# A change to a kernel

A Trainium2 kernel in raw Bass. Each change is traced through the code before it is run; then its result is given, and at the end why.

## The inputs

From the reference program:

~~~python
kernel_name = 'mk_xattn_ffn_d1_seqx_r4_2b3bef'
~~~

The reference program's inputs, by name, type and shape:

~~~text
x: float32 [8, 512, 512]
ctx_2048: float32 [8, 1601, 512]
L0_xattn_wq: float32 [512, 512]
L0_xattn_bq: float32 [512]
L0_xattn_wkv: float32 [1024, 512]
L0_xattn_bkv: float32 [1024]
L0_xattn_wp: float32 [512, 512]
L0_xattn_bp: float32 [512]
L0_ffn_w_gate: float32 [512, 8]
L0_ffn_wi_0: float32 [8, 512, 256]
L0_ffn_wi_1: float32 [8, 512, 256]
L0_ffn_wo: float32 [8, 256, 512]
~~~

## The kernel

This version passes the check below. Parts that the changes do not touch are left out, as marked.

~~~python
import itertools
from contextlib import ExitStack, contextmanager
import concourse.bass as bass
from concourse import mybir
F32 = mybir.dt.float32
F16 = mybir.dt.float16
BF16 = mybir.dt.bfloat16
I32 = mybir.dt.int32
U32 = mybir.dt.uint32
ALU = mybir.AluOpType
ACT = mybir.ActivationFunctionType
AX = mybir.AxisListType
P = 128
B, N, C = 8, 512, 512
M = 1601
H, DH = 16, 32
E, TOPK, FF = 8, 2, 256
# ... lines 18 to 24 left out
WSCALE = 64.0
# ... lines 26 to 29 left out
def phase(nc):
    with ExitStack() as held:
        sems = []
        def sem(name):
            sems.append(held.enter_context(nc.semaphore(name)))
            return sems[-1]
        with nc.Block() as block:
            yield block, sem
        for s in sems:
            nc.gpsimd.sem_clear(s)
        nc.all_engine_barrier()
class Steps:
    def __init__(self, eng, sem):
        self.eng, self.sem, self.n = eng, sem, 0
# ... lines 44 to 47 left out
def sbuf(nc, held, name, shape, dt):
    return held.enter_context(nc.sbuf_tensor(name, shape, dt))
def banks(nc, held, names, dt=F32):
    n = 512 if dt == F32 else 1024
    return [held.enter_context(nc.psum_tensor(x, [P, n], dt)) for x in names]
# ... lines 53 to 62 left out
        def _(pool):
            pool.memset(k["ones"][:, :], 1.0).then_inc(filled, 1)
            pool.wait_ge(filled, 1)
            pool.affine_select(out=k["id32"][:, :], in_=k["ones"][:, :], compare_op=ALU.is_equal, fill=0.0,
                               base=0, pattern=[[-1, P]], channel_multiplier=1).then_inc(cut, 1)
        @block.vector
        def _(dve):
            dve.wait_ge(cut, 1)
            dve.tensor_copy(k["id16"][:, :], k["id32"][:, :])
            dve.tensor_copy(k["idb"][:, :], k["id32"][:, :])
    return k
def quantize_weight(nc, k, tag, w, w_t, s_row=None, s_col=None):
    with ExitStack() as held, phase(nc) as (block, sem):
# ... lines 76 to 84 left out
        loaded, step, quantized, spread, turned, rowed = (
            sem(x) for x in ("w_loaded", "w_step", "w_quantized", "w_spread", "w_turned", "w_rowed"))
        @block.sync
        def _(sp):
            sp.dma_start(w_n[:, :, :], w.rearrange("(t p) c -> p t c", p=P)).then_inc(loaded, 16)
# ... lines 90 to 113 left out
        def _(pe):
            pe.wait_ge(spread, 1)
            for t in range(CC):
                last = pe.matmul(ps_s[:, t * P:(t + 1) * P], k["ones"][:, :], diag[:, t, :], start=True, stop=True)
            last.then_inc(rowed, 1)
            pe.wait_ge(quantized, 1)
            for half in range(2):
                for c in range(2 * half, 2 * half + 2):
                    for t in range(CC):
                        at = (c % 2) * C + t * P
                        last = pe.transpose(ps_t[half][:, at:at + P], w_q[:, t, c * P:(c + 1) * P], k["idb"][:, :])
                last.then_inc(turned, 1)
def split_kv_weight(nc, wkv_t, wkv):
    with ExitStack() as held, phase(nc) as (block, sem):
        raw = sbuf(nc, held, "kv_raw", [P, CC, 2 * C], F32)
        loaded, high = sem("kv_loaded"), sem("kv_high")
        @block.sync
        def _(sp):
            for c in range(CC):
                sp.dma_start(raw[:, c, :], wkv_t[c * P:(c + 1) * P, :]).then_inc(loaded, 16)
        @block.vector
        def _(dve):
            dve.wait_ge(loaded, 16 * CC)
            for c in range(CC):
                dve.tensor_scalar(wkv[:, 0, c, :], raw[:, c, :], WSCALE, None, ALU.mult).then_inc(high, 1)
            for c in range(CC):
                dve.wait_ge(high, c + 1)
                dve.scalar_tensor_tensor(out=wkv[:, 1, c, :], in0=raw[:, c, :], scalar=WSCALE,
                                         in1=wkv[:, 0, c, :], op0=ALU.mult, op1=ALU.subtract)
# ... lines 143 to 145 left out
    done(dve.scalar_tensor_tensor(out=tmp, in0=var, scalar=EPS, in1=tmp, op0=ALU.add, op1=ALU.mult))
    done(dve.tensor_scalar(tmp, tmp, -0.5, 1.5, ALU.mult, ALU.add))
    done(dve.tensor_tensor(rstd, rstd, tmp, ALU.mult))
ROUNDS = 4
# ... lines 150 to 165 left out
TT = B * N // P
TILES = 72
# ... lines 168 to 173 left out
    kind, _, r = job
# ... lines 175 to 193 left out
        self.table = {}
# ... lines 195 to 255 left out
        self.work, self.bank, self.turn, self.finish = {}, {}, {}, {}
# ... lines 257 to 288 left out
def attention_pass(nc, k, t):
    plan = Plan()
    with phase(nc) as (block, sem):
# ... lines 292 to 305 left out
        xn_out = [sem(f"a_xn_out{n}") for n in range(2)]
# ... lines 307 to 320 left out
        def context_low(eng, b, n):
# ... lines 322 to 325 left out
            eng.tensor_tensor(t["ctx"][:, 1, c, a:e], t["ctx_raw"][p % NRAW][:, 0:e - a], t["ctx"][:, 0, c, a:e],
                              ALU.subtract).then_inc(ctx_split, 1)
        @block.sync
        def _(sp):
# ... lines 330 to 353 left out
            for s in range(FIRST, END):
                for b, _ in plan.at("q_load", s):
# ... lines 356 to 358 left out
                    sp.dma_start(t["xm"][:, :, :],
                                 t["x"][b * N:(b + 1) * N, :].rearrange("(t p) c -> p t c", p=P)).then_inc(q_in, 16)
# ... lines 361 to 371 left out
                for b, _ in plan.at("sx_load", s):
# ... lines 373 to 375 left out
                    sp.dma_start(t["sx_row"][:, :],
                                 t["sx"][b * N:(b + 1) * N][None, :].to_broadcast([P, N])).then_inc(sx_in, 16)
                for b, kb in plan.at("q_store", s):
# ... lines 379 to 382 left out
                    sp.dma_start(t["q_full"][kb, :, b * N:(b + 1) * N], t["xm"][:, kb, :]).then_inc(q_out[i % 2], 16)
# ... lines 384 to 388 left out
                for b, m in plan.at("x2_store", s):
                    sp.wait_ge(x2_ready, b * QT + m + 1)
                    sp.dma_start(token_rows(t["x2"], b, m), t["o_full"][b % 2][:, m, :]).then_inc(x2_out[m], 16)
                for b, m in plan.at("xn_store", s):
# ... lines 393 to 399 stand in the diff
        def _(pe):
            def do_scores(s):
                v, j, g = s // SLOTS, s % SLOTS // GROUPS, s % GROUPS
# ... lines 403 to 540 left out
        def _(act):
            def exponentials(s):
# ... lines 543 to 548 left out
                act.activation(t["p"][s % NP][0:r, 0:len(tiles) * N], t["ps_s"][s % 2][0:r, 0:len(tiles) * N],
                               ACT.Exp, scale=float(DH) ** -0.5 / WSCALE).then_inc(shifted, 1)
# ... lines 551 to 573 left out
            def context_high(b, n):
# ... lines 575 to 580 left out
                act.copy(t["ctx"][:, 0, c, a:e], t["ctx_raw"][p % NRAW][:, 0:e - a]).then_inc(ctx_high, 1)
            for s in range(FIRST, END):
# ... lines 583 to 603 left out
                for b, m in plan.at("q_turned", s):
# ... lines 605 to 608 left out
                    act.copy(t["xq_t"][:, :, m * P:(m + 1) * P],
                             bank(job)[:, :].bitcast(BF16)[:, 0:C].rearrange("p (c n) -> p c n", c=CC)).then_inc(freed(job), 1)
# ... lines 611 to 624 left out
                for b, m in plan.at("turned", s):
# ... lines 626 to 630 left out
                    act.copy(t["oq_t"][:, :, :],
                             bank(job)[:, :].bitcast(BF16)[:, 0:C].rearrange("p (c n) -> p c n", c=CC)).then_inc(freed(job), 1)
# ... lines 633 to 637 left out
                for b, m in plan.at("high", s):
                    i = b * QT + m
                    act.wait_ge(centred, i + 1)
                    if i >= 2:
                        act.wait_ge(xn_out[i % 2], 16 * (i // 2))
# ... lines 643 to 645 left out
                for b, m in plan.at("xn_copy", s):
# ... lines 647 to 649 left out
                    if i >= 2:
                        wait_matmuls(act, ("gate", (i - 2) // QT, (i - 2) % QT))
# ... lines 652 to 654 left out
        def _(dve):
            done = Steps(dve, dve_step)
            def low_probabilities(s):
# ... lines 658 to 662 left out
                high = full.bitcast(BF16).rearrange("p (n two) -> p n two", two=2)[:, :, 1]
# ... lines 664 to 775 left out
                    dve.scalar_tensor_tensor(out=t["xn_parts"][i % 2][:, 1, :], in0=t["o_full"][b % 2][:, m, :],
                                             scalar=t["rstd"][:, m:m + 1], in1=t["xn_parts"][i % 2][:, 0, :],
                                             op0=ALU.mult, op1=ALU.subtract).then_inc(xn_low, 1)
# ... lines 779 to 847 left out
        sb = lambda name, shape, dt=F32: sbuf(nc, held, "a_" + name, shape, dt)
# ... lines 849 to 861 left out
        t["xn_parts"] = [sb(f"xn_parts{n}", [P, 2, C], F16) for n in range(2)]
# ... lines 863 to 874 left out
def judge_range(nc, k, t):
    with ExitStack() as held, phase(nc) as (block, sem):
        sb = lambda name, shape: sbuf(nc, held, "j_" + name, shape, F32)
# ... lines 878 to 898 left out
        def _(pe):
            pe.wait_ge(ready, 1)
            pe.matmul(ps[0:1, 0:1], fit[:, :], k["ones"][:, 0:1], start=True, stop=True).then_inc(summed, 1)
def attention_with_maximum(nc, k, t):
    ROUNDS = [range(0, 8), range(8, KT)]
    with ExitStack() as held:
        sb = lambda name, shape: sbuf(nc, held, "g_" + name, shape, F32)
# ... lines 906 to 920 left out
        with nc.Fori(0, B) as b, nc.Fori(0, NBLK) as kb, phase(nc) as (block, sem):
# ... lines 922 to 929 left out
            def _(sp):
                sp.dma_start(ctx[:, :, :], t["ctx_t"][bass.ds(b, 1), :, :].rearrange("a (c p) n -> p (a c) n", p=P)).then_inc(loaded, 16)
                for n in range(2):
                    sp.dma_start(w[:, n, :, :], t["wkv_t"][:, bass.ds(kb * P + n * C, P)].rearrange("(c p) f -> p c f", p=P)).then_inc(loaded, 16)
                with nc.allow_non_contiguous_dma(reason="one bias for each partition"):
                    sp.dma_start(bk[:, :], t["bkv"][bass.ds(kb * P, P)].rearrange("(p a) -> p a", a=1)).then_inc(loaded, 16)
                sp.dma_start(bv[:, :], t["bkv"][bass.ds(kb * P + C, P)][None, :].to_broadcast([P, P])).then_inc(loaded, 16)
                with nc.allow_non_contiguous_dma(reason="one bias for each partition"):
                    sp.dma_start(bq[:, :], t["bq_in"][bass.ds(kb * P, P)].rearrange("(p a) -> p a", a=1)).then_inc(loaded, 16)
                sp.dma_start(q_t[:, :], t["q_full"][bass.ds(kb, 1), :, bass.ds(b * N, N)].rearrange("a p n -> (a p) n")).then_inc(loaded, 16)
                sp.wait_ge(biased, 1)
                sp.dma_start(t["o"][bass.ds(b * N, N), bass.ds(kb * P, P)].rearrange("(t p) c -> p t c", p=P), out[:, :, :]).then_inc(stored, 16)
                sp.wait_ge(stored, 16)
# ... lines 943 to 985 left out
            def _(act):
                for i in range(len(STEPS)):
                    act.wait_ge(topped, i + 1)
                    if i > 0:
                        act.wait_ge(turned, 2 * i)
                        act.wait_ge(normed, i)
                    act.activation(prob[:, :], ps_s[:, 0:M], ACT.Exp, bias=top[:, 0:1], scale=scale,
                                   accum_out=total[:, 0:1]).then_inc(raised, 1)
# ... lines 994 to 1031 left out
def project_outputs(nc, k, t):
    with ExitStack() as held:
        sb = lambda name, shape, dt=F32: sbuf(nc, held, "u_" + name, shape, dt)
        o, xin, x2 = ([sb(f"{x}{n}", [P, QT, C]) for n in range(2)] for x in ("o", "xin", "x2"))
        oy, y, xn = sb("oy", [P, QT, C]), sb("y", [P, QT, C]), sb("xn", [P, QT, C])
        oq = [sb(f"oq{n}", [P, QT, C], BF16) for n in range(2)]
        oqt = sb("oqt", [P, CC, N], BF16)
        parts = [sb(f"parts{n}", [P, QT, 2, C], F16) for n in range(2)]
# ... lines 1040 to 1044 left out
        ps_y = banks(nc, held, [f"u_py{n}" for n in range(QT)])
# ... lines 1046 to 1048 left out
        with nc.Fori(0, B // ROUNDS) as i, phase(nc) as (block, sem):
# ... lines 1050 to 1054 left out
            o_in, x_in, x2_out, xn_out = (
                [sem(f"u_{x}{n}") for n in range(2)] for x in ("o_in", "x_in", "x2_out", "xn_out"))
            @block.sync
            def _(sp):
                rows = lambda a, n: a[bass.ds(i * (ROUNDS * N) + n * N, N), :].rearrange("(t p) c -> p t c", p=P)
                def load(n):
# ... lines 1061 to 1063 left out
                    sp.dma_start(o[n % 2][:, :, :], rows(t["o"], n)).then_inc(o_in[n % 2], 16)
                    sp.dma_start(xin[n % 2][:, :, :], rows(t["x"], n)).then_inc(x_in[n % 2], 16)
                load(0)
                load(1)
                for n in range(ROUNDS):
                    sp.wait_ge(x2_ready, QT * (n + 1))
                    sp.dma_start(rows(t["x2"], n), x2[n % 2][:, :, :]).then_inc(x2_out[n % 2], 16)
                    if n + 2 < ROUNDS:
# ... lines 1072 to 1078 stand in the diff
            @block.gpsimd
            def _(pool):
                def add_bias(n):
                    pool.wait_ge(x_in[n % 2], 16 * (n // 2 + 1))
                    pool.tensor_tensor(xin[n % 2][:, :, :], xin[n % 2][:, :, :],
                                       t["bp_row"][:, None, :].to_broadcast([P, QT, C]), ALU.add).then_inc(biased, 1)
                add_bias(0)
                for n in range(ROUNDS):
# ... lines 1087 to 1096 left out
                    pool.wait_ge(high, n + 1)
                    pool.tensor_tensor(parts[n % 2][:, :, 1, :], xn[:, :, :], parts[n % 2][:, :, 0, :],
                                       ALU.subtract).then_inc(split, 1)
            @block.scalar
            def _(act):
# ... lines 1102 to 1107 left out
                for n in range(ROUNDS):
# ... lines 1109 to 1113 left out
                    if n >= 1:
                        act.wait_ge(split, n)
# ... lines 1116 to 1120 left out
                    if n >= 2:
                        act.wait_ge(xn_out[n % 2], 16 * (n // 2))
                    act.copy(parts[n % 2][:, :, 0, :], xn[:, :, :]).then_inc(high, 1)
                    for g in range(4):
                        act.wait_ge(xn_turned, 4 * n + g + 1)
                        if n >= 1 and g == 0:
                            act.wait_ge(gated, n)
# ... lines 1128 to 1130 left out
            def _(dve):
                done = Steps(dve, step)
                def quantize(n):
# ... lines 1134 to 1143 left out
                    dve.tensor_scalar(oq[n % 2][:, :, :], o[n % 2][:, :, :], ROUND, None, ALU.subtract).then_inc(quantized, 1)
                def read_logits(n):
                    dve.wait_ge(gated, n + 1)
# ... lines 1147 to 1177 left out
            def _(pe):
# ... lines 1179 to 1198 left out
                for n in range(ROUNDS):
                    if n + 1 < ROUNDS:
                        project(n + 1)
                    for g in range(4):
                        if g == 0:
                            pe.wait_ge(high, n + 1)
                        if g == 2:
                            pe.wait_ge(split, n + 1)
# ... lines 1207 to 1217 left out
                    for m in range(QT):
                        for part in range(2):
                            for c in range(CC):
                                last = pe.matmul(ps_g[:, m * 2 * E:(m + 1) * 2 * E],
                                                 parts_t[:, part, c, m * P:(m + 1) * P], t["gate"][:, c, :],
# ... lines 1223 to 1228 stand in the diff
        raw = [sbuf(nc, held, f"e_raw{n}", [P, 2, 2 * FF], F32) for n in range(PIECES)]
        loaded = [sem(f"e_loaded{n}") for n in range(PIECES)]
        high, split = sem("e_high"), sem("e_split")
        def weight_piece(e, n, part):
            return t["wi"][:, e, part, 2 * n:2 * n + 2, :] if n < 2 else t["wo"][:, e, part, :, :]
        sb = lambda name, shape, dt=F32: sbuf(nc, held, "r_" + name, shape, dt)
# ... lines 1235 to 1242 left out
        gap, ratio, first = (sb(n, [P, TT]) for n in ("gap", "ratio", "first"))
        pos, where_f, where, within_f, within = (
            sb("pos", [P, TOPK, TT]), sb("where_f", [P, TOPK, TT]), sb("where", [P, TOPK, TT], F16),
            sb("within_f", [P, TOPK, TT]), sb("within", [P, TOPK, TT], F16))
        w_high = sb("w_high", [P, TOPK, TT], F16)
        w_low = sb("w_low", [P, TOPK, TT], F16)
# ... lines 1249 to 1260 stand in the diff
        tile_i = sb("tile_i", [1, TILES], I32)
        tile_f = sb("tile_f", [1, TILES])
        passed = sb("passed", [1, TILES, E])
        of_tile = sb("of_tile", [1, TILES])
        before = sb("before", [P, P])
        before_b = sb("before_b", [P, P], BF16)
        ones_b = sb("ones_b", [P, P], BF16)
        ps_before, ps_total, ps_table = banks(nc, held, ["r_pb", "r_pt", "r_ps"])
        made, spread, step, hot_ready, summed, gap_ready, ratio_ready, tile_ready, listed = (
            sem("r_" + n) for n in ("made", "spread", "step", "hot_ready", "summed", "gap_ready", "ratio_ready",
                                    "tile_ready", "listed"))
        marked = [sem(f"r_marked{c}") for c in range(TOPK)]
        @block.gpsimd
        def _(pool):
            pool.iota(experts_i[:, :], [[1, E]], base=0, channel_multiplier=0)
            pool.iota(tile_i[:, :], [[1, TILES]], base=0, channel_multiplier=0)
            pool.iota(lane_i[:, :, :], [[1, P]], base=0, channel_multiplier=0)
            pool.iota(number_i[:, :, :], [[1, TILES]], base=0, channel_multiplier=0)
            pool.iota(block_i[:, :], [[1, TT]], base=0, channel_multiplier=0)
            pool.iota(row_i[:, :], [[1, 1]], base=1, channel_multiplier=1)
            pool.affine_select(out=before[:, :], in_=k["ones"][:, :], compare_op=ALU.is_gt, fill=0.0, base=0,
                               pattern=[[1, P]], channel_multiplier=-1).then_inc(made, 1)
        @block.sync
        def _(sp):
            for e in range(E):
                for n in range(PIECES):
                    if e >= 1:
                        sp.wait_ge(split, PIECES * (e - 1) + n + 1)
                    for h in range(2):
                        if n < 2:
                            sp.dma_start(raw[n][:, :, h * FF:(h + 1) * FF],
                                         (t["wi_0"], t["wi_1"])[h][e, n * 2 * P:(n + 1) * 2 * P, :]
                                         .rearrange("(c p) f -> p c f", p=P)).then_inc(loaded[n], 16)
                        else:
                            sp.dma_start(raw[n][:, h, :], t["w_out"][e, h * P:(h + 1) * P, :]).then_inc(loaded[n], 16)
        @block.scalar
        def _(act):
            def high_pieces(experts):
                for e in experts:
                    for n in range(PIECES):
# ... lines 1301 to 1314 stand in the diff
        def _(pe):
            pe.wait_ge(hot_ready, 1)
            flat = any_hot_b[:, :, :].rearrange("p t e -> p (t e)")
            pe.matmul(ps_before[:, 0:TT * E], before_b[:, :], flat, start=True, stop=True)
            pe.matmul(ps_total[:, 0:TT * E], ones_b[:, :], flat, start=True, stop=True).then_inc(summed, 1)
# ... lines 1320 to 1326 stand in the diff
        @block.vector
        def _(dve):
            done = Steps(dve, step)
            pieces = iter([(e, n) for e in range(E) for n in range(PIECES)])
            def low_pieces(count):
                flat = lambda a: a.rearrange("p a b -> p (a b)")
                for e, n in itertools.islice(pieces, count):
                    dve.wait_ge(high, PIECES * e + n + 1)
                    dve.scalar_tensor_tensor(out=flat(weight_piece(e, n, 1)), in0=flat(raw[n][:, :, :]),
                                             scalar=WSCALE, in1=flat(weight_piece(e, n, 0)), op0=ALU.mult,
                                             op1=ALU.subtract).then_inc(split, 1)
# ... lines 1338 to 1343 left out
            dve.tensor_tensor(gap[:, :], best[:, :, 1], best[:, :, 0], ALU.subtract).then_inc(gap_ready, 1)
# ... lines 1345 to 1379 left out
            done(dve.tensor_tensor(starts[:, :], e_src[:, :], tiles[:, :], ALU.subtract))
            done(dve.tensor_scalar(base[:, :], starts[:, :], float(P), None, ALU.mult))
            done(dve.tensor_tensor(place[:, :, :], src[:, :, :], total[:, :, :], ALU.subtract))
            done(dve.tensor_tensor(place[:, :, :], place[:, :, :], base[:, None, :].to_broadcast([P, TT, E]), ALU.add))
            done(dve.tensor_tensor(flat(place), flat(place), ps_before[:, 0:TT * E], ALU.add))
            low_pieces(2)
            for c in range(TOPK):
# ... lines 1387 to 1393 stand in the diff
            dve.tensor_copy(where[:, :, :], where_f[:, :, :])
            done(dve.scalar_tensor_tensor(out=within_f[:, :, :], in0=where_f[:, :, :], scalar=float(-P), in1=pos[:, :, :],
                                          op0=ALU.mult, op1=ALU.add))
            dve.tensor_copy(within[:, :, :], within_f[:, :, :])
            dve.wait_ge(ratio_ready, 1)
            done(dve.tensor_scalar(first[:, :], ratio[:, :], 1.0, None, ALU.add))
            done(dve.reciprocal(first[:, :], first[:, :]))
            dve.tensor_copy(t["weights"][:, 0, :], first[:, :])
            done(dve.tensor_tensor(t["weights"][:, 1, :], ratio[:, :], first[:, :], ALU.mult))
# ... lines 1403 to 1420 stand in the diff
            done(dve.tensor_reduce(of_tile[:, :], passed[:, :, :], AX.X, ALU.add))
            done(dve.tensor_scalar(of_tile[:, :], of_tile[:, :], -1.0, None, ALU.add))
# ... lines 1423 to 1429 stand in the diff
                                          op0=ALU.mult, op1=ALU.add))
# ... lines 1431 to 1456 stand in the diff
        @block.gpsimd
# ... lines 1458 to 1474 stand in the diff
                sp.wait_ge(y_out[n], 16 * (TILES // NY))
        @block.tensor
        def _(pe):
            def turn_x(n):
# ... lines 1479 to 1486 stand in the diff
                pe.wait_ge(x_copied, n + 1)
                if n >= 2:
                    pe.wait_ge(multiplied, n - 1)
                for m in range(TERMS * CC):
                    c, term = m // TERMS, m % TERMS
                    x_part, w_part = (0, 1, 0)[term], (0, 0, 1)[term]
                    last = pe.matmul(ps_h[n % 2][:, :], xt[n % 2][:, x_part, c, :],
# ... lines 1494 to 1496 left out
            def turn_inner(n):
                pe.wait_ge(split, n + 1)
                if n >= 2:
                    pe.wait_ge(i_copied, n - 1)
                for part in range(2):
                    for m in range(MB):
                        at = (part * MB + m) * P
                        last = pe.transpose(ps_i[n % 2][:, at:at + P], parts[n % 2][:, part, m * P:(m + 1) * P],
                                            k["id16"][:, :])
                last.then_inc(i_turned, 1)
            def produce(n, e):
# ... lines 1508 to 1513 stand in the diff
                    last = pe.matmul(ps_y[n % 2][:, :], it[n % 2][:, i_part, c, :],
                                     t["wo"][:, bass.ds(e, 1), w_part, c, :].rearrange("p a f -> p (a f)"),
                                     start=(m == 0), stop=(m == TERMS * MB - 1))
                last.then_inc(produced, 1)
            experts = {}
            turn_x(0)
            for n in range(TILES + 2):
# ... lines 1521 to 1525 left out
                if n + 1 < TILES:
# ... lines 1527 to 1530 left out
        def _(act):
            def finish(n):
                act.wait_ge(produced, n + 1)
                if n >= NY:
                    act.wait_ge(y_out[n % NY], 16 * (n // NY))
                act.activation(y[n % NY][:, :], ps_y[n % 2][:, :], ACT.Copy,
                               scale=t["slot_weight"][:, n:n + 1]).then_inc(y_ready, 1)
            for n in range(TILES):
                act.wait_ge(hidden, n + 1)
                act.activation(gate[n % 2][:, :], ps_h[n % 2][:, 0:FF], ACT.Silu, scale=1.0 / WSCALE).then_inc(gated, 1)
                act.wait_ge(multiplied, n + 1)
                act.copy(parts[n % 2][:, 0, :], inner[n % 2][:, :]).then_inc(high, 1)
                if n >= 2:
                    finish(n - 2)
            finish(TILES - 2)
            finish(TILES - 1)
        @block.vector
        def _(dve):
            def copy_x(n):
                dve.wait_ge(x_turned, n + 1)
                if n >= 2:
                    dve.wait_ge(hidden, n - 1)
                dve.tensor_copy(xt[n % 2][:, :, :, :].rearrange("p s c n -> p (s c n)"), ps_x[n % 2][:, :]).then_inc(x_copied, 1)
            def copy_inner(n):
                dve.wait_ge(i_turned, n + 1)
                if n >= 2:
# ... lines 1557 to 1612 stand in the diff
    t = {"x": x, "out": out, "ctx_t": ctx_t, "wkv_t": wkv_t, "bkv": bkv, "bq_in": bq, "wi_0": wi_0, "wi_1": wi_1,
         "w_out": w_out}
    for name, shape, dt in (
        ("q_full", (NBLK, P, B * N), F32),
# ... lines 1617 to 1634 stand in the diff
            t["wp_t"] = sbuf(nc, outputs, "wp_t", [P, CC, C], BF16)
            t["o_inv"] = sbuf(nc, outputs, "o_inv", [P, UNITS, HB, QT], F32)
            t["moments"] = sbuf(nc, outputs, "moments", [P, TT, 2], F32)
            with ExitStack() as early:
                t["wkv"] = sbuf(nc, early, "wkv", [P, 2, CC, 2 * C], F16)
                t["wq_t"] = sbuf(nc, early, "wq_t", [P, CC, C], BF16)
                t["bk"], t["bv_row"] = sbuf(nc, early, "bk", [P, NBLK], F32), sbuf(nc, early, "bv_row", [P, C], F32)
                t["sq"], t["bq"] = (sbuf(nc, early, n, [P, NBLK], F32) for n in ("sq", "bq"))
                with ExitStack() as first, phase(nc) as (block, sem):
                    gate_raw = sbuf(nc, first, "gate_raw", [P, CC, E], F32)
                    rows_in, high = sem("rows_in"), sem("gate_high")
                    @block.sync
                    def _(sp):
                        sp.dma_start(t["bp_row"][:, :], bp[None, :].to_broadcast([P, C])).then_inc(rows_in, 16)
                        sp.dma_start(t["bv_row"][:, :], bkv[C:2 * C][None, :].to_broadcast([P, C])).then_inc(rows_in, 16)
                        sp.dma_start(gate_raw[:, :, :], w_gate.rearrange("(c p) e -> p c e", p=P)).then_inc(rows_in, 16)
                        with nc.allow_non_contiguous_dma(reason="one bias for each partition"):
                            sp.dma_start(t["bk"][:, :], bkv[0:C].rearrange("(k p) -> p k", p=P)).then_inc(rows_in, 16)
                            sp.dma_start(t["bq"][:, :], bq.rearrange("(k p) -> p k", p=P)).then_inc(rows_in, 16)
                        sp.wait_ge(rows_in, 80)
                    @block.vector
                    def _(dve):
                        dve.memset(k["eps"][:, :], EPS)
                        dve.wait_ge(rows_in, 80)
                        dve.tensor_scalar(t["bk"][:, :], t["bk"][:, :], WSCALE, None, ALU.mult)
                        dve.tensor_scalar(t["gate"][:, :, 0:E], gate_raw[:, :, :], WSCALE, None, ALU.mult).then_inc(high, 1)
                        dve.wait_ge(high, 1)
                        dve.scalar_tensor_tensor(out=t["gate"][:, :, E:2 * E], in0=gate_raw[:, :, :], scalar=WSCALE,
                                                 in1=t["gate"][:, :, 0:E], op0=ALU.mult, op1=ALU.subtract)
# ... lines 1664 to 1668 left out
            unfit = nc.values_load(t["unfit"][0:1, 0:1], min_val=0, max_val=1)
            with nc.If(unfit > 0):
                attention_with_maximum(nc, k, t)
# ... lines 1672 to 1684 stand in the diff
    from concourse import mybir as _mybir
    from concourse.bass_utils import run_bass_kernel_spmd as _run
    nc = _bacc.Bacc("TRN2", target_bir_lowering=False, num_devices=1)
# ... lines 1688 to 1700 left out
~~~

## The check

Each version is built for the chip and then run in the instruction-level simulator with its race detector on. The run must end, and the outputs must be finite and agree with the reference within bounds. A version can fail by a data race, a semaphore race, a deadlock, NaN or inf, wrong values, a read of memory that it has not written, or a refusal by the build. The simulator fills memory that was never written with NaN and refuses most reads of bytes that still belong to an earlier tile.

## Change 1, to the kernel above

~~~diff
--- before.py
+++ after.py
@@ -393,7 +393,7 @@
                     i = b * QT + m
                     sp.wait_ge(xn_low, i + 1)
                     sp.dma_start(token_rows(t["xn"], b, m),
-                                 t["xn_parts"][i % 2][:, :, :].rearrange("p s c -> p (s c)")).then_inc(xn_out[i % 2], 16)
+                                 t["xn_parts"][i % 2][:, :, :].rearrange("p s c -> p (s c)").bitcast(F32)).then_inc(xn_out[i % 2], 16)
             for n in range(2):
                 sp.wait_ge(xn_out[n], 16 * B * QT // 2)
         @block.tensor
@@ -1072,7 +1072,7 @@
                         load(n + 2)
                     sp.wait_ge(split, n + 1)
                     sp.dma_start(rows(t["xn"], n),
-                                 parts[n % 2][:, :, :, :].rearrange("p t s c -> p t (s c)")).then_inc(xn_out[n % 2], 16)
+                                 parts[n % 2][:, :, :, :].rearrange("p t s c -> p t (s c)").bitcast(F32)).then_inc(xn_out[n % 2], 16)
                 for n in range(2):
                     sp.wait_ge(x2_out[n], 16 * ROUNDS // 2)
                     sp.wait_ge(xn_out[n], 16 * ROUNDS // 2)
@@ -1223,6 +1223,8 @@
                                                  start=(part == 0 and c == 0), stop=(part == 1 and c == CC - 1))
                     last.then_inc(gated, 1)
 PIECES = 3
+VALUES = 6
+NOWHERE = 1 << 20
 MB = FF // P
 def route(nc, k, t):
     with ExitStack() as held, phase(nc) as (block, sem):
@@ -1249,12 +1251,17 @@
         block_i, block_f = sb("block_i", [P, TT], I32), sb("block_f", [P, TT], F16)
         row_i, row_1 = sb("row_i", [P, 1], I32), sb("row_1", [P, 1])
         spare = sb("spare", [P, 1])
-        lane_i, lane = sb("lane_i", [P, P, 1], I32), sb("lane", [P, P, TT], F16)
-        number_i, number = sb("number_i", [P, TILES, 1], I32), sb("number", [P, TILES, TT], F16)
+        lane_i, number_i = sb("lane_i", [P, P, 1], I32), sb("number_i", [P, TILES, 1], I32)
         lane_hot = [sb(f"lane_hot{c}", [P, P, TT], F16) for c in range(TOPK)]
-        tile_hot = [sb(f"tile_hot{c}", [P, TILES, TT], F16) for c in range(TOPK)]
-        marks = [sb(f"marks{c}", [P, 4, TILES, TT], F16) for c in range(TOPK)]
-        table = sb("table", [P, 4, TILES])
+        marks = [sb(f"marks{c}", [P, VALUES, TILES, TT], F16) for c in range(TOPK)]
+        tile_hot = [marks[c][:, VALUES - 1, :, :] for c in range(TOPK)]
+        number = marks[1][:, 2, :, :]
+        lane = marks[1][:, 0:2, :, :].rearrange("p v q n -> p (v q n)")[:, 0:P * TT].rearrange("p (l n) -> p l n", n=TT)
+        second, tile_1, other_tile, other_lane = (
+            sb("second", [P, TOPK, TT]), sb("tile_1", [P, TOPK, TT]), sb("other_tile", [P, TOPK, TT], F16),
+            sb("other_lane", [P, TOPK, TT], F16))
+        partner = sb("partner", [P, TILES])
+        table = sb("table", [P, VALUES, TILES])
         empty, token = sb("empty", [P, TILES]), sb("token", [P, TILES])
         experts_i = sb("experts_i", [P, E], I32)
         experts = sb("experts", [P, E])
@@ -1301,14 +1308,14 @@
                         act.wait_ge(loaded[n], 32 * (e + 1))
                         act.mul(weight_piece(e, n, 0), raw[n][:, :, :], WSCALE).then_inc(high, 1)
             act.wait_ge(made, 1)
-            act.copy(lane[:, :, :], lane_i[:, :, :].to_broadcast([P, P, TT]))
-            act.copy(number[:, :, :], number_i[:, :, :].to_broadcast([P, TILES, TT])).then_inc(spread, 1)
+            act.copy(lane, lane_i[:, :, :].to_broadcast([P, P, TT]))
+            act.copy(number, number_i[:, :, :].to_broadcast([P, TILES, TT])).then_inc(spread, 1)
             act.wait_ge(gap_ready, 1)
             act.activation(ratio[:, :], gap[:, :], ACT.Exp, scale=1.0 / WSCALE).then_inc(ratio_ready, 1)
             high_pieces(range(0, 4))
             for c in range(TOPK):
-                act.wait_ge(tile_ready, c + 1)
-                act.activation(marks[c][:, 0, :, :], tile_hot[c][:, :, :], ACT.Identity,
+                act.wait_ge(tile_ready, TOPK)
+                act.activation(marks[c][:, 0, :, :], tile_hot[c], ACT.Identity,
                                scale=row_1[:, 0:1]).then_inc(marked[c], 1)
                 high_pieces(range(4 + 2 * c, 6 + 2 * c))
         @block.tensor
@@ -1320,7 +1327,7 @@
             for c in range(TOPK):
                 pe.wait_ge(marked[c], 2)
                 for n in range(TT):
-                    last = pe.matmul(ps_table[:, 0:4 * TILES], lane_hot[c][:, :, n],
+                    last = pe.matmul(ps_table[:, 0:VALUES * TILES], lane_hot[c][:, :, n],
                                      marks[c][:, :, :, n].rearrange("p v q -> p (v q)"),
                                      start=(c == 0 and n == 0), stop=(c == TOPK - 1 and n == TT - 1))
             last.then_inc(listed, 1)
@@ -1387,7 +1394,6 @@
                 last = dve.tensor_tensor(hot[:, c, :, :], hot[:, c, :, :], place[:, :, :], ALU.mult)
             done(last)
             done(dve.tensor_reduce(pos[:, :, :], hot[:, :, :, :], AX.X, ALU.add))
-            dve.tensor_copy(t["rows"][:, :, :], pos[:, :, :])
             done(dve.tensor_scalar(where_f[:, :, :], pos[:, :, :], 1.0 / P, -0.5 + 0.5 / P, ALU.mult, ALU.add))
             done(dve.tensor_scalar(where_f[:, :, :], where_f[:, :, :], ROUND, None, ALU.add))
             done(dve.tensor_scalar(where_f[:, :, :], where_f[:, :, :], ROUND, None, ALU.subtract))
@@ -1403,18 +1409,31 @@
             done(dve.tensor_copy(w_high[:, :, :], t["weights"][:, :, :]))
             done(dve.tensor_tensor(w_low[:, :, :], t["weights"][:, :, :], w_high[:, :, :], ALU.subtract))
             low_pieces(2)
+            done(dve.tensor_tensor(second[:, 1, :], pos[:, 1, :], pos[:, 0, :], ALU.is_gt))
+            dve.tensor_scalar(second[:, 0, :], second[:, 1, :], -1.0, 1.0, ALU.mult, ALU.add)
+            done(dve.tensor_scalar(tile_1[:, :, :], where_f[:, :, :], 1.0, None, ALU.add))
+            for c in range(TOPK):
+                dve.tensor_tensor(other_tile[:, c, :], tile_1[:, 1 - c, :], second[:, c, :], ALU.mult)
+                last = dve.tensor_tensor(other_lane[:, c, :], within_f[:, 1 - c, :], second[:, c, :], ALU.mult)
+            done(last)
             dve.wait_ge(spread, 1)
             for c in range(TOPK):
+                dve.tensor_tensor(lane_hot[c][:, :, :], lane, within[:, c, None, :].to_broadcast([P, P, TT]), ALU.is_equal)
+            for c in range(TOPK):
+                dve.tensor_tensor(tile_hot[c], number, where[:, c, None, :].to_broadcast([P, TILES, TT]),
+                                  ALU.is_equal).then_inc(tile_ready, 1)
+            dve.wait_ge(tile_ready, TOPK)
+            low_pieces(1)
+            for c in range(TOPK):
                 over = lambda a: a[:, c, None, :].to_broadcast([P, TILES, TT])
-                dve.tensor_tensor(tile_hot[c][:, :, :], number[:, :, :], over(where), ALU.is_equal).then_inc(tile_ready, 1)
-                dve.wait_ge(tile_ready, c + 1)
-                dve.tensor_tensor(lane_hot[c][:, :, :], lane[:, :, :],
-                                  within[:, c, None, :].to_broadcast([P, P, TT]), ALU.is_equal)
-                dve.tensor_tensor(marks[c][:, 1, :, :], tile_hot[c][:, :, :],
+                dve.tensor_tensor(marks[c][:, 1, :, :], tile_hot[c],
                                   block_f[:, None, :].to_broadcast([P, TILES, TT]), ALU.mult)
+                dve.tensor_tensor(marks[c][:, 2, :, :], tile_hot[c], over(w_high), ALU.mult)
                 low_pieces(2)
-                dve.tensor_tensor(marks[c][:, 2, :, :], tile_hot[c][:, :, :], over(w_high), ALU.mult)
-                dve.tensor_tensor(marks[c][:, 3, :, :], tile_hot[c][:, :, :], over(w_low), ALU.mult).then_inc(marked[c], 1)
+                dve.tensor_tensor(marks[c][:, 3, :, :], tile_hot[c], over(w_low), ALU.mult)
+                dve.tensor_tensor(marks[c][:, 4, :, :], tile_hot[c], over(other_tile), ALU.mult)
+                dve.wait_ge(marked[c], 1)
+                dve.tensor_tensor(tile_hot[c], tile_hot[c], over(other_lane), ALU.mult).then_inc(marked[c], 1)
                 low_pieces(2)
             done(dve.tensor_tensor(passed[:, :, :], tile_f[:, :, None].to_broadcast([1, TILES, E]),
                                    starts[0:1, None, :].to_broadcast([1, TILES, E]), ALU.is_ge))
@@ -1423,7 +1442,7 @@
             dve.tensor_copy(t["expert_of"][:, :], of_tile[:, :])
             low_pieces(3)
             dve.wait_ge(listed, 1)
-            done(dve.tensor_copy(table[:, :, :].rearrange("p v q -> p (v q)"), ps_table[:, 0:4 * TILES]))
+            done(dve.tensor_copy(table[:, :, :].rearrange("p v q -> p (v q)"), ps_table[:, 0:VALUES * TILES]))
             dve.tensor_tensor(t["slot_weight"][:, :], table[:, 2, :], table[:, 3, :], ALU.add)
             dve.tensor_scalar(empty[:, :], table[:, 0, :], 0.0, None, ALU.is_equal)
             done(dve.scalar_tensor_tensor(out=token[:, :], in0=table[:, 1, :], scalar=float(P), in1=table[:, 0, :],
@@ -1431,26 +1450,43 @@
             done(dve.tensor_scalar(empty[:, :], empty[:, :], spare[:, 0:1], None, ALU.mult))
             done(dve.tensor_tensor(token[:, :], token[:, :], empty[:, :], ALU.add))
             dve.tensor_scalar(t["slots"][:, :], token[:, :], -1.0, None, ALU.add)
+            done(dve.tensor_scalar(empty[:, :], table[:, 4, :], 0.5, float(NOWHERE), ALU.is_lt, ALU.mult))
+            done(dve.scalar_tensor_tensor(out=partner[:, :], in0=table[:, 4, :], scalar=float(P), in1=table[:, 5, :],
+                                          op0=ALU.mult, op1=ALU.add))
+            done(dve.scalar_tensor_tensor(out=partner[:, :], in0=partner[:, :], scalar=float(-P), in1=empty[:, :],
+                                          op0=ALU.add, op1=ALU.max))
+            dve.tensor_copy(t["partners"][:, :], partner[:, :])
+            dve.scalar_tensor_tensor(out=t["targets"][:, :], in0=token[:, :], scalar=-1.0, in1=empty[:, :],
+                                     op0=ALU.add, op1=ALU.max)
             done(dve.tensor_scalar(t["slot_weight"][:, :], t["slot_weight"][:, :], 1.0 / WSCALE, None, ALU.mult))
             low_pieces(E * PIECES)
-NX = 4
+NX = 6
 NY = 4
+NZ = 5
+NR = 3
+BEHIND = 6
+ADDED = 4
 def run_experts(nc, k, t):
     with ExitStack() as held, phase(nc) as (block, sem):
         sb = lambda name, shape, dt: sbuf(nc, held, "f_" + name, shape, dt)
-        xs = [sb(f"xs{n}", [P, 2 * C], F16) for n in range(NX)]
+        xs = [sb(f"xs{n}", [P, 2 * C], F32) for n in range(NX)]
         xt = [sb(f"xt{n}", [P, 2, CC, P], F16) for n in range(2)]
         gate = [sb(f"gate{n}", [P, FF], F32) for n in range(2)]
         inner = [sb(f"inner{n}", [P, FF], F32) for n in range(2)]
         parts = [sb(f"parts{n}", [P, 2, FF], F16) for n in range(2)]
         it = [sb(f"it{n}", [P, 2, MB, P], F16) for n in range(2)]
         y = [sb(f"y{n}", [P, C], F32) for n in range(NY)]
+        z = [sb(f"z{n}", [P, C], F32) for n in range(NZ)]
+        other = [sb(f"other{n}", [P, C], F32) for n in range(NR)]
         ps_x = banks(nc, held, ["f_px0", "f_px1"], F16)
         ps_h = banks(nc, held, ["f_ph0", "f_ph1"])
         ps_i = banks(nc, held, ["f_pi0", "f_pi1"], F16)
         ps_y = banks(nc, held, ["f_py0", "f_py1"])
         x_in = [sem(f"f_x_in{n}") for n in range(NX)]
         y_out = [sem(f"f_y_out{n}") for n in range(NY)]
+        z_out = [sem(f"f_z_out{n}") for n in range(NZ)]
+        other_in = [sem(f"f_other_in{n}") for n in range(NR)]
+        cleared, begun, added = sem("f_cleared"), sem("f_begun"), sem("f_added")
         x_turned, x_copied, hidden, gated, multiplied, high, split, i_turned, i_copied, produced, y_ready = (
             sem("f_" + n) for n in ("x_turned", "x_copied", "hidden", "gated", "multiplied", "high", "split",
                                     "i_turned", "i_copied", "produced", "y_ready"))
@@ -1458,17 +1494,39 @@
         def _(pool):
             def gather(n):
                 if n >= NX:
-                    pool.wait_ge(x_turned, n - NX + 1)
+                    pool.wait_ge(begun, n - NX + 1)
                 pool.indirect_dma_start(
-                    out=xs[n % NX][:, :], out_offset=None, in_=t["xn"][:, :],
+                    out=xs[n % NX][:, :], out_offset=None, in_=t["xr"][:, :],
                     in_offset=bass.IndirectOffsetOnAxis(ap=t["slots"][:, n:n + 1], axis=0)).then_inc(x_in[n % NX], 16)
-            for n in range(TILES):
-                gather(n)
+            def gather_other(n):
+                if n == 0:
+                    pool.wait_ge(cleared, 1)
+                if n >= NR:
+                    pool.wait_ge(added, n - NR + 1)
+                if n >= 1:
+                    pool.wait_ge(y_out[(n - 1) % NY], 16 * ((n - 1) // NY + 1))
+                pool.indirect_dma_start(
+                    out=other[n % NR][:, :], out_offset=None, in_=t["ys"][:, :],
+                    in_offset=bass.IndirectOffsetOnAxis(ap=t["partners"][:, n:n + 1], axis=0),
+                    bounds_check=TILES * P - 1, oob_is_err=False).then_inc(other_in[n % NR], 16)
+            def scatter(n):
+                pool.wait_ge(added, n + 1)
+                pool.indirect_dma_start(
+                    out=t["out"][:, :], out_offset=bass.IndirectOffsetOnAxis(ap=t["targets"][:, n:n + 1], axis=0),
+                    in_=z[n % NZ][:, :], in_offset=None,
+                    bounds_check=B * N - 1, oob_is_err=False).then_inc(z_out[n % NZ], 16)
+            for n in range(TILES + BEHIND + 3):
+                if n < TILES:
+                    gather(n)
+                if BEHIND <= n < TILES + BEHIND:
+                    gather_other(n - BEHIND)
+                if n >= BEHIND + 3:
+                    scatter(n - BEHIND - 3)
+            for n in range(NZ):
+                pool.wait_ge(z_out[n], 16 * len(range(n, TILES, NZ)))
         @block.sync
         def _(sp):
             for n in range(TILES):
-                if n % 2 == 1 and n // 2 < TT:
-                    sp.dma_start(t["res"][:, n // 2, :], t["x2"][n // 2 * P:(n // 2 + 1) * P, :]).then_inc(t["res_in"], 16)
                 sp.wait_ge(y_ready, n + 1)
                 sp.dma_start(t["ys"][n * P:(n + 1) * P, :], y[n % NY][:, :]).then_inc(y_out[n % NY], 16)
             for n in range(NY):
@@ -1479,8 +1537,9 @@
                 pe.wait_ge(x_in[n % NX], 16 * (n // NX + 1))
                 if n >= 2:
                     pe.wait_ge(x_copied, n - 1)
+                parts_x = xs[n % NX][:, 0:C].bitcast(F16)
                 for b in range(2 * CC):
-                    last = pe.transpose(ps_x[n % 2][:, b * P:(b + 1) * P], xs[n % NX][:, b * P:(b + 1) * P],
+                    last = pe.transpose(ps_x[n % 2][:, b * P:(b + 1) * P], parts_x[:, b * P:(b + 1) * P],
                                         k["id16"][:, :])
                 last.then_inc(x_turned, 1)
             def hide(n, e):
@@ -1508,6 +1567,7 @@
                 pe.wait_ge(i_copied, n + 1)
                 if n >= 2:
                     pe.wait_ge(y_ready, n - 1)
+                    pe.wait_ge(begun, n - 1)
                 for m in range(TERMS * MB):
                     c, term = m // TERMS, m % TERMS
                     i_part, w_part = (0, 1, 0)[term], (0, 0, 1)[term]
@@ -1557,56 +1617,37 @@
                     dve.wait_ge(produced, n - 1)
                 dve.tensor_copy(it[n % 2][:, :, :, :].rearrange("p s m n -> p (s m n)"),
                                 ps_i[n % 2][:, 0:2 * MB * P]).then_inc(i_copied, 1)
+            def begin_sum(n):
+                dve.wait_ge(produced, n + 1)
+                if n >= NZ:
+                    dve.wait_ge(z_out[n % NZ], 16 * (n // NZ))
+                dve.scalar_tensor_tensor(out=z[n % NZ][:, :], in0=ps_y[n % 2][:, :], scalar=t["slot_weight"][:, n:n + 1],
+                                         in1=xs[n % NX][:, C:2 * C], op0=ALU.mult,
+                                         op1=ALU.add).then_inc(begun, 1)
+            def add_other(n):
+                dve.wait_ge(other_in[n % NR], 16 * (n // NR + 1))
+                dve.tensor_tensor(z[n % NZ][:, :], z[n % NZ][:, :], other[n % NR][:, :], ALU.add).then_inc(added, 1)
+            for n in range(NR):
+                last = dve.memset(other[n][:, :], 0.0)
+            last.then_inc(cleared, 1)
             copy_x(0)
-            for n in range(TILES):
-                if n >= 1:
+            for n in range(TILES + ADDED):
+                if 1 <= n <= TILES:
                     copy_inner(n - 1)
                 if n + 1 < TILES:
                     copy_x(n + 1)
-                dve.wait_ge(gated, n + 1)
-                dve.scalar_tensor_tensor(out=inner[n % 2][:, :], in0=ps_h[n % 2][:, FF:2 * FF],
-                                         scalar=1.0 / WSCALE, in1=gate[n % 2][:, :], op0=ALU.mult,
-                                         op1=ALU.mult).then_inc(multiplied, 1)
-                dve.wait_ge(high, n + 1)
-                dve.tensor_tensor(parts[n % 2][:, 1, :], inner[n % 2][:, :], parts[n % 2][:, 0, :],
-                                  ALU.subtract).then_inc(split, 1)
-            copy_inner(TILES - 1)
-def combine(nc, t):
-    with ExitStack() as held, phase(nc) as (block, sem):
-        NB = 4
-        rows = [sbuf(nc, held, f"c_rows{n}", [P, TOPK, C], F32) for n in range(NB)]
-        res = t["res"]
-        y_in = [sem(f"c_y_in{n}") for n in range(NB)]
-        out = sem("c_out")
-        first, second = sem("c_first"), sem("c_second")
-        @block.gpsimd
-        def _(pool):
-            for n in range(TT):
-                if n >= NB:
-                    pool.wait_ge(second, n - NB + 1)
-                for c in range(TOPK):
-                    pool.indirect_dma_start(
-                        out=rows[n % NB][:, c, :], out_offset=None, in_=t["ys"][:, :],
-                        in_offset=bass.IndirectOffsetOnAxis(ap=t["rows"][:, c, n:n + 1], axis=0)).then_inc(y_in[n % NB], 16)
-        @block.vector
-        def _(dve):
-            for n in range(TT):
-                if n == 0:
-                    dve.wait_ge(t["res_in"], 16 * TT)
-                dve.wait_ge(y_in[n % NB], 16 * TOPK * (n // NB + 1))
-                dve.scalar_tensor_tensor(out=res[:, n, :], in0=rows[n % NB][:, 0, :],
-                                         scalar=1.0, in1=res[:, n, :],
-                                         op0=ALU.mult, op1=ALU.add).then_inc(first, 1)
-                dve.wait_ge(first, n + 1)
-                dve.scalar_tensor_tensor(out=res[:, n, :], in0=rows[n % NB][:, 1, :],
-                                         scalar=1.0, in1=res[:, n, :],
-                                         op0=ALU.mult, op1=ALU.add).then_inc(second, 1)
-        @block.scalar
-        def _(act):
-            for n in range(TT):
-                act.wait_ge(second, n + 1)
-                act.dma_start(t["out"][n * P:(n + 1) * P, :], res[:, n, :]).then_inc(out, 16)
-            act.wait_ge(out, 16 * TT)
+                if n < TILES:
+                    dve.wait_ge(gated, n + 1)
+                    dve.scalar_tensor_tensor(out=inner[n % 2][:, :], in0=ps_h[n % 2][:, FF:2 * FF],
+                                             scalar=1.0 / WSCALE, in1=gate[n % 2][:, :], op0=ALU.mult,
+                                             op1=ALU.mult).then_inc(multiplied, 1)
+                    dve.wait_ge(high, n + 1)
+                    dve.tensor_tensor(parts[n % 2][:, 1, :], inner[n % 2][:, :], parts[n % 2][:, 0, :],
+                                      ALU.subtract).then_inc(split, 1)
+                if 2 <= n < TILES + 2:
+                    begin_sum(n - 2)
+                if n >= ADDED:
+                    add_other(n - ADDED)
 def program(nc, x, ctx_t, wq, bq, wkv_t, bkv, wp, bp, w_gate, wi_0, wi_1, w_out, out):
     x = x.rearrange("b n c -> (b n) c")
     out = out.rearrange("b n c -> (b n) c")
@@ -1617,18 +1658,18 @@
         ("q_t", (2, NBLK, P, B * N), F16),
         ("sx", (B * N,), F32),
         ("o", (B * N, C), F32),
-        ("x2", (B * N, C), F32),
-        ("xn", (B * N, 2 * C), F16),
+        ("xr", (B * N, 2 * C), F32),
         ("ys", (TILES * P, C), F32),
     ):
         t[name] = nc.dram_tensor("d_" + name, shape, dt).ap()
+    t["xn"], t["x2"] = t["xr"][:, 0:C], t["xr"][:, C:2 * C]
     with ExitStack() as held:
         sb = lambda name, shape, dt=F32: sbuf(nc, held, name, shape, dt)
         k = make_constants(nc, held)
         k["eps"] = sb("eps", [P, 1])
         t["unfit"] = sb("unfit", [1, 1], I32)
         t["gate"], t["logits"] = sb("gate", [P, CC, 2 * E], F16), sb("logits", [P, TT, E])
-        t["rows"], t["weights"] = sb("rows", [P, TOPK, TT], U32), sb("weights", [P, TOPK, TT])
+        t["weights"] = sb("weights", [P, TOPK, TT])
         t["expert_of"] = sb("expert_of", [1, TILES], I32)
         with ExitStack() as outputs:
             t["bp_row"], t["sp_row"] = (sbuf(nc, outputs, n, [P, C], F32) for n in ("bp_row", "sp_row"))
@@ -1672,13 +1713,10 @@
                 project_outputs(nc, k, t)
         t["wi"] = sb("wi_parts", [P, E, 2, CC, 2 * FF], F16)
         t["wo"] = sb("wo_parts", [P, E, 2, MB, C], F16)
-        t["slots"] = sb("slots", [P, TILES], U32)
+        t["slots"], t["partners"], t["targets"] = (sb(n, [P, TILES], U32) for n in ("slots", "partners", "targets"))
         t["slot_weight"] = sb("slot_weight", [P, TILES])
         route(nc, k, t)
-        t["res"] = sb("res", [P, TT, C])
-        t["res_in"] = held.enter_context(nc.semaphore("res_in"))
         run_experts(nc, k, t)
-        combine(nc, t)
 def kernel(**inputs):
     import numpy as _np
     import concourse.bacc as _bacc
~~~

### Trace

1. The diff, in order.
 - Both xn stores bitcast the F16 source to F32; sems `xn_out` unchanged.
 - `route`: new `VALUES = 6`, `NOWHERE`. `lane`, `number` and `tile_hot` become views inside `marks`. New `second`, `tile_1`, `other_tile`, `other_lane`, `partner`; `table` grows to 6 rows.
 - ACT writes the new views and waits for `tile_ready` at 2. PE's table matmul has 432 columns. DVE order changes: six marks, with a wait on `marked[c]`. `partners` and `targets` are computed.
 - `run_experts`: `NX` 6, `xs` F32; `z` (5), `other` (3); sems `z_out`, `other_in`, `cleared`, `begun`, `added`. The pool gathers xr and partners and scatters to `out`. PE waits on `begun`. DVE gets `begin_sum` and `add_other`.
 - `combine`, `res`, `res_in` and `rows` are removed; `xr` merges xn and x2 in DRAM.

2. xn store shapes. `xn_parts` is 2*512 F16 = 1024 elements, so the bitcast gives 512 F32. `t["xr"][:, 0:C]` has 512 F32 columns. They match, and the DMA has equal dtypes on both sides, so there is no cast. In `project_outputs` the last dim `(s c)` is 1024 F16, again 512 F32. x2 fills columns 512:1024, so the two stores touch disjoint bytes.

3. Do the overlaid views in `route` fit? `lane` needs 128*32 = 4096 elements; `marks[1][:, 0:2]` holds 2*72*32 = 4608. `number` is row 2 and `tile_hot[1]` is row 5. None overlap. `lane` and `number` are written by ACT before `spread`, and DVE waits `spread, 1`. ACT overwrites `marks[1]` row 0 only after `act.wait_ge(tile_ready, TOPK)`. DVE's reads of `lane` and `number` precede or carry those increments. DVE's own overwrite of rows 1 and 2 follows `dve.wait_ge(tile_ready, TOPK)`.

4. Does the in-place `tile_hot[c]` product destroy ACT's input? `dve.wait_ge(marked[c], 1)` stands before it, and only ACT can give the first increment, since DVE's own comes after that wait. PE waits for 2. No semaphore race there.

5. Can that new wait deadlock with weight loading? ACT finishes `high_pieces(range(0, 4))` before `marked[0]`; its last load needs 9 `split` counts. DVE visibly does 2+2+1+2 = 7 pieces before that wait, plus those in omitted lines. For `marked[1]`, expert 5 needs 15, against 11 visible plus the omitted ones. The deciding `low_pieces` calls in lines 1345 to 1379 are left out, so no failure can be claimed.

6. Table and indices. 6*72 = 432 F32 fits one 512-column bank. `v` steps 2304 and `q` steps 32 with 72*32 = 2304, so the merge is legal. For a second copy, partner = (tile+1)*128 + lane - 128. Otherwise row 4 is 0, `empty` is 2^20, and the max gives 2^20, outside both bounds. An empty slot likewise gets 2^20. Values up to 72 and 127 are exact in F16.

7. Is the partner already stored? Its position is smaller and its expert differs, so its tile is at most n-1. `gather_other(n)` waits for `y_out` of tile n-1; the earlier calls on the same queue waited for every earlier tile. Rows skipped by the bounds check hold zero from the memset or older finite data, and such rows are not scattered. Whether the detector takes an indirect access as the whole of `ys` or `out`, the Trainium skill does not say; no finding rests on that.

8. Slot reuse. `gather(n)` waits `begun` at n-5, hence after `begin_sum(n-6)`, which itself follows `produced` and so PE's transpose of that slot. `gather_other(n)` waits `added` at n-2, freeing tile n-3's slot. `begin_sum(n)` waits `z_out` for tile n-5: n=5 waits z_out[0] at 16. All three rings are protected.

9. Could these waits form a cycle? Take a middle tile n. `begin_sum(n)` runs in DVE trip n+2 and needs `scatter(n-5)`, at pool trip n+4. Before it, gather(n+4) needs `begun` n-1 (DVE trip n), and gather_other(n-2) needs `added` n-4 (DVE trip n-1). Both are earlier. `add_other(n)` in trip n+4 needs gather_other(n) at pool trip n+6, behind gather(n+6), needing `begun` n+1, from trip n+2. No cycle shows. At the end, pool trips 72 to 80 only drain partners and scatters, and DVE trips 67 to 75 supply them.

10. `add_other(n)` reads `z` from `begin_sum(n)` on DVE without a direct wait. For a middle n, begin_sum(n+2) comes first in the same trip and waits for produce(n+2), which waited `begun` n+1, so the write is complete. For tiles 70 and 71 no such produce exists: tile 70 has begin_sum(71) between. For tile 71, trip 73 gives begin_sum(71), trip 74 add_other(70), trip 75 add_other(71). Intervening DVE instructions separate them, and the skill's vector page measured one as enough to remove staleness, though no semaphore closes it.

11. `ps_y`. DVE in `begin_sum`: `dve.wait_ge(produced, n + 1)`, then `in0=ps_y[n % 2][:, :]`. ACT in `finish`: `act.wait_ge(produced, n + 1)`, then `ps_y[n % 2][:, :]`. The write side is safe, since PE waits both `y_ready` and `begun` at n-1. What orders the two readers? Tile 0: ACT's trip 2 does the `high` copy, then `finish(0)`. DVE's trip 2 waits `high` at 3, does the split, then `begin_sum(0)`. Both become ready on the same stretch of time.

12. Does another wait separate them? DVE does not wait on `y_ready`. ACT waits on `y_out` of tile n-4 and on `produced`, not on `begun` of tile n. Tile 36 is the same in trip 38, bank 0. Tile 71: `finish(71)` stands in ACT's tail and `begin_sum(71)` in DVE trip 73, still with only `produced` at 72 in common. So for all 72 tiles two engines read one bank, all 128 partitions and 512 columns, unordered. Before the change only ACT read `ps_y`. By contrast `ps_h` is read by ACT and then by DVE behind `gated`.

13. Is read against read harmless? The Trainium skill's PSUM page says that ScalarE and VectorE reads of the same bank and quadrant at one time raise a collision, with wrong data for readers, and that the hardware does not arbitrate. This is therefore an unordered PSUM bank conflict.

14. Space. `run_experts` gains 16384 (xs) + 10240 (z) + 6144 (other) = 32768 bytes per partition, while `res` gives back 65536. `route` loses 22016 and gains about 20064. `z` and `other` are SBUF operands, and DVE takes only one PSUM input in `begin_sum`. These are legal.

15. Weighing: the rings, indices and overlays close on named waits. The tail of step 10 and the unseen pieces of step 5 remain lesser doubts. The unordered reads of `ps_y` recur for every tile and are met first at tile 0. The forecast is a data race by a PSUM bank conflict, with some doubt whether the detector counts two reads.

Verdict before the run: it fails with a data race (chance of passing: 30 in 100).

### Result

The version failed with a data race.

~~~text
PsumBankConflict: PSUM bank conflict (core 0): DVE READ(f_py0) and the earlier Activation READ(f_py0) both use PSUM bank 6, partitions 0-31, and nothing orders them: the earlier instruction is Activation instruction #1732 and engine DVE is only synchronized with Activation instructions through #1731.
Prior Instruction I-49382 : ACT Activation wait:S[f_produced]>=1 out=[dt.float32@f_y0_set:[[512, 128], [1, 512]]] in=[dt.float32@f_py0_set:[[512, 128], [1, 512]], 0, dt.float32@slot_weight_set:[[72, 128], [1, 1]], 0] func=ActivationFunctionType.Copy  update:S[f_y_ready]++1
Current Instruction I-49901 : DVE TensorScalarPtr wait:S[f_produced]>=1 out=[dt.float32@f_z0_set:[[512, 128], [1, 512]]] in=[dt.float32@f_py0_set:[[512, 128], [1, 512]], dt.float32@slot_weight_set:[[72, 128], [1, 1]], dt.float32@f_xs0_set+512:[[1024, 128], [1, 512]]] op0=AluOpType.mult reverse0=False op1=AluOpType.add reverse1=False apply_transpose=False is_tensor_scalar_addr=False is_scalar_tensor_tensor=True is_tensor_tensor_scan=False negate_second_output=False  update:S[f_begun]++1
~~~

## Trying a fix

Steps 11 to 13 found this: at tile 0 the ACT read of `f_py0` in `finish` and the DVE read in `begin_sum` share only `produced`, so DVE is synchronized through #1731, not #1732. `begin_sum` needs `y_ready`. Step 10's tail, where `add_other` lacks `begun`, is mended too.

~~~diff
--- before.py
+++ after.py
@@ -1619,5 +1619,5 @@
                                 ps_i[n % 2][:, 0:2 * MB * P]).then_inc(i_copied, 1)
             def begin_sum(n):
-                dve.wait_ge(produced, n + 1)
+                dve.wait_ge(y_ready, n + 1)
                 if n >= NZ:
                     dve.wait_ge(z_out[n % NZ], 16 * (n // NZ))
@@ -1626,4 +1626,5 @@
                                          op1=ALU.add).then_inc(begun, 1)
             def add_other(n):
+                dve.wait_ge(begun, n + 1)
                 dve.wait_ge(other_in[n % NR], 16 * (n // NR + 1))
                 dve.tensor_tensor(z[n % NZ][:, :], z[n % NZ][:, :], other[n % NR][:, :], ALU.add).then_inc(added, 1)
~~~

`y_ready` at n+1 follows ACT's read, and ACT waited for `produced`, so DVE is ordered behind both engines. The next ACT read of that bank follows `produce(n + 2)`, which waits for `begun`. `finish(n)` needs only DVE work before `begin_sum(n)` and the store of tile n-4, so no cycle shows. The `begun` wait closes the last two tiles' reads of `z`. The main risk left is how the detector treats the indirect accesses of `ys` and `out`. Chance of passing: 77 in 100.

The patched version passed the check.

The run confirms that a wait for `y_ready` cures the conflict; the patched version was not run on a chip. The two reads of one bank can no longer overlap. No run tested the `begun` wait alone, and it adds order that tiles 70 and 71 alone lack. The forecast's "`finish(n)` needs only DVE work" is too narrow: `act.wait_ge(produced, n + 1)` also needs PE's `produce(n)`, whose own `begun` wait is for `n - 1`.

## Why change 1 failed

The deciding rule is on the Trainium skill's PSUM page: two engines may not use one bank and quadrant unordered, reads against reads included. Before the change ACT was the only reader of `ps_y`, and PE's wait for `y_ready` kept the next write behind that read.

A chip would be harmed when the reads overlap: the skill page reports a collision error, status 1004, and wrong data for the readers. This kernel on a chip is not run.

The trace in hindsight. Steps 11 to 13 decided it and hold. The message also settles step 15's doubt whether the detector counts two reads. Step 5's deadlock doubt rested on left-out `low_pieces` calls; the failing run got through `route`, so that doubt is settled in the simulator. Step 10's `z` dependence for tiles 70 and 71 is not settled by the failing run, which stopped at tile 0. The patched version orders it with `dve.wait_ge(begun, n + 1)`, but no run shows whether the check would have refused it without that wait. Step 7's doubt about the extent of indirect accesses is settled for this check alone: the patched version passed with the accesses to `ys` and `out` unchanged.

To carry over. When a change gives a PSUM bank a second reading engine and both read the same quadrant, look for a wait, or a chain of waits through other engines, that puts one read behind the other: a shared producer semaphore orders each after the write but not against the other.
